# A change to a kernel

A Trainium2 kernel in Tile. Each change is traced through the code before it is run; then its result is given, and at the end why.

## The inputs

From the reference program:

~~~python
kernel_name = 'mk_conv_attn_hybrid_d2_conv_nhwc256_ae8ea6'
~~~

The reference program's inputs, by name, type and shape:

~~~text
x: float32 [4, 32, 96, 256]
L0_conv_t_in_w: float32 [1024, 256]
L0_conv_t_conv_w: float32 [512, 4]
L0_conv_t_conv_b: float32 [512]
L0_conv_t_xproj_w: float32 [48, 512]
L0_conv_t_dt_w: float32 [512, 16]
L0_conv_t_dt_b: float32 [512]
L0_conv_t_A_log: float32 [512, 16]
L0_conv_t_D: float32 [512]
L0_conv_t_out_w: float32 [256, 512]
L0_conv_d_in_w: float32 [1024, 256]
L0_conv_d_conv_w: float32 [512, 4]
L0_conv_d_conv_b: float32 [512]
L0_conv_d_xproj_w: float32 [48, 512]
L0_conv_d_dt_w: float32 [512, 16]
L0_conv_d_dt_b: float32 [512]
L0_conv_d_A_log: float32 [512, 16]
L0_conv_d_D: float32 [512]
L0_conv_d_out_w: float32 [256, 512]
L1_attn_Wt: float32 [256, 32]
L1_attn_Wx: float32 [256, 32]
L1_attn_bh: float32 [32]
L1_attn_Wa: float32 [32, 1]
L1_attn_ba: float32 [1]
L1_ffn_W_gat: float32 [256, 16]
L1_ffn_att_src: float32 [4, 4]
L1_ffn_att_dst: float32 [4, 4]
L1_ffn_b_gat: float32 [16]
L1_ffn_ln_gamma: float32 [16]
L1_ffn_ln_beta: float32 [16]
L1_ffn_W1: float32 [4, 256, 512]
L1_ffn_b1: float32 [4, 512]
L1_ffn_W2: float32 [4, 512, 256]
L1_ffn_b2: float32 [4, 256]
L1_ffn_edge_index: int32 [2, 1048576]
~~~

## The kernel

This version passes the check below. Parts that the changes do not touch are left out, as marked.

~~~python
from contextlib import ExitStack
import concourse.bass as bass
import concourse.tile as tile
from concourse import bass_isa, mybir
from concourse._compat import with_exitstack
F32 = mybir.dt.float32
I32 = mybir.dt.int32
AF = mybir.ActivationFunctionType
ALU = mybir.AluOpType
AX = mybir.AxisListType
PSUM = bass.MemoryType.PSUM
P = 128
B, NV, S, C = 4, 32, 96, 256
TOK = NV * S
M = B * TOK
NT = TOK // P
KC = C // P
DI, DS, DR, DCONV = 512, 16, 16, 4
EC = DI // P
GN_G = 32
T = 384
SG = 4
U_ATT = 32
R_ATT = P // U_ATT
JB = 512
NJ = TOK // JB
HEADS, NEXP, FF = 4, 4, 512
HF = HEADS * NEXP
NE = 1048576
ECH = 4
EW = NE // P // ECH
EU, EG = 64, 2
NH = M // P
SRC_BITS = 14
VALID = 1 << (2 * SRC_BITS)
ROW = HEADS + HF
def mamba_weights(nc, pool, w, name):
    t = {}
    def load(key, shape, ap):
        t[key] = pool.tile(shape, F32, tag=f"{name}_{key}", name=f"{name}_{key}")
        nc.sync.dma_start(t[key], ap)
    load("in", [P, KC, 2 * DI], w["in_wT"].rearrange("(k p) e -> p k e", p=P))
    load("conv", [P, EC, DCONV], w["conv_w"].rearrange("(c p) k -> p c k", p=P))
    load("convb", [P, EC], w["conv_b"])
    load("xproj", [P, EC, DR + 2 * DS], w["xproj_wT"].rearrange("(c p) f -> p c f", p=P))
    load("dt", [DR, DI], w["dt_wT"])
    load("dtb", [P, EC], w["dt_b"])
    load("A", [P, EC, DS], w["A_log"].rearrange("(c p) s -> p c s", p=P))
    load("D", [P, EC], w["D"])
    load("out", [P, EC, C], w["out_wT"].rearrange("(c p) d -> p c d", p=P))
    nc.scalar.activation(t["A"], t["A"], AF.Exp)
    nc.vector.tensor_scalar(t["A"], t["A"], -1.0, None, ALU.mult)
    return t
def mamba_block(nc, pools, w, ident, xin, L):
    wk, st, ps, ps_y = pools
    nseq = T // L
    xc = wk.tile([P, EC, T], F32, tag="xc", name="xc", bufs=2)
    zs = wk.tile([P, EC, T], F32, tag="zs", name="zs", bufs=2)
    for e in range(2 * EC):
        px = ps.tile([P, T], F32, tag="pp", name="px")
        for k in range(KC):
            nc.tensor.matmul(px, w["in"][:, k, e * P:(e + 1) * P], xin[:, k, :],
                             start=(k == 0), stop=(k == KC - 1))
        if e >= EC:
            nc.scalar.activation(zs[:, e - EC, :], px, AF.Silu)
            continue
        acc = xc[:, e, :]
        nc.scalar.activation(acc, px, AF.Identity, bias=w["convb"][:, e:e + 1],
                             scale=w["conv"][:, e, DCONV - 1:DCONV])
        a3 = acc.rearrange("p (q l) -> p q l", l=L)
        p3 = px.rearrange("p (q l) -> p q l", l=L)
        for j in range(1, DCONV):
            nc.vector.scalar_tensor_tensor(
                a3[:, :, j:], p3[:, :, :L - j], w["conv"][:, e, DCONV - 1 - j:DCONV - j],
                a3[:, :, j:], ALU.mult, ALU.add)
        nc.scalar.activation(acc, acc, AF.Silu)
    pd = ps.tile([P, T], F32, tag="pp", name="pd")
    NF = DR + 2 * DS
    for e in range(EC):
        nc.tensor.matmul(pd[:NF, :], w["xproj"][:, e, :], xc[:, e, :],
                         start=(e == 0), stop=(e == EC - 1))
    dbl = wk.tile([NF, T], F32, tag="dbl", name="dbl", bufs=2)
    nc.vector.tensor_copy(dbl, pd[:NF, :])
    dt = wk.tile([P, EC, T], F32, tag="dt", name="dt", bufs=2)
    for e in range(EC):
        pt = ps.tile([P, T], F32, tag="pp", name="pt")
        nc.tensor.matmul(pt, w["dt"][:, e * P:(e + 1) * P], dbl[:DR, :], start=True, stop=True)
        nc.vector.tensor_scalar(dt[:, e, :], pt, w["dtb"][:, e:e + 1], None, ALU.add)
    ua = st.tile([P, EC, T], F32, tag="dB", name="ua")
    ub = st.tile([P, EC, T], F32, tag="h", name="ub")
    nc.scalar.activation(ua, dt, AF.Abs)
    nc.scalar.activation(ua, ua, AF.Exp, scale=-1.0)
    nc.vector.tensor_scalar(ub, ua, 1.0, None, ALU.add)
    nc.vector.scalar_tensor_tensor(ua, ub, 1.0, ua, ALU.subtract, ALU.subtract)
    nc.scalar.activation(ub, ub, AF.Ln)
    nc.vector.tensor_tensor(ub, ub, ua, ALU.subtract)
    nc.vector.scalar_tensor_tensor(dt, dt, 0.0, ub, ALU.max, ALU.add)
    dtu = wk.tile([P, EC, T], F32, tag="dtu", name="dtu", bufs=1)
    nc.vector.tensor_tensor(dtu, dt, xc, ALU.mult)
    py = [ps_y.tile([P, T], F32, tag=f"py{e}", name=f"py{e}") for e in range(EC)]
    for g in range(DS // SG):
        bc = []
        for o, name in ((DR, "bB"), (DR + DS, "bC")):
            t = st.tile([P, SG, T], F32, tag=name, name=name)
            for s in range(SG):
                r = o + g * SG + s
                pb = ps.tile([P, T], F32, tag="pb", name="pb")
                nc.tensor.matmul(pb, ident[:NF, r:r + 1].to_broadcast([NF, P]), dbl,
                                 start=True, stop=True)
                nc.scalar.copy(t[:, s, :], pb)
            bc.append(t)
        for e in range(EC):
            dA = st.tile([P, SG, T], F32, tag="dA", name="dA")
            for s in range(SG):
                nc.scalar.activation(dA[:, s, :], dt[:, e, :], AF.Exp,
                                     scale=w["A"][:, e, g * SG + s:g * SG + s + 1])
            nc.gpsimd.memset(dA.rearrange("p s (q l) -> p (s q) l", l=L)[:, :, 0:1], 0.0)
            dB = st.tile([P, SG, T], F32, tag="dB", name="dB")
            mul = nc.gpsimd if e == EC - 1 else nc.vector
            mul.tensor_tensor(dB, bc[0], dtu[:, e, :].unsqueeze(1).to_broadcast([P, SG, T]),
                              ALU.mult)
            h = st.tile([P, SG, T], F32, tag="h", name="h")
            nc.vector.tensor_tensor_scan(
                h.rearrange("p s t -> p (s t)"), dA.rearrange("p s t -> p (s t)"),
                dB.rearrange("p s t -> p (s t)"), 0.0, ALU.mult, ALU.add)
            nc.vector.tensor_tensor(h, h, bc[1], ALU.mult)
            for s in range(SG):
                nc.tensor.matmul(py[e], ident, h[:, s, :], start=(g == 0 and s == 0),
                                 stop=(g == DS // SG - 1 and s == SG - 1))
    yv = wk.tile([P, EC, T], F32, tag="yv", name="yv", bufs=1)
    for e in range(EC):
        nc.vector.scalar_tensor_tensor(yv[:, e, :], xc[:, e, :], w["D"][:, e:e + 1], py[e],
                                       ALU.mult, ALU.add)
    nc.vector.tensor_tensor(yv, yv, zs, ALU.mult)
    return yv
def layer0(tc, ident, a, x1):
    nc = tc.nc
    with ExitStack() as ctx:
        const = ctx.enter_context(tc.tile_pool(name="l0c", bufs=1))
        xp = ctx.enter_context(tc.tile_pool(name="l0x", bufs=1))
        wk = ctx.enter_context(tc.tile_pool(name="l0w", bufs=1))
        st = ctx.enter_context(tc.tile_pool(name="l0s", bufs=2))
        ps = ctx.enter_context(tc.tile_pool(name="l0p", bufs=2, space=PSUM))
        ps_y = ctx.enter_context(tc.tile_pool(name="l0y", bufs=1, space=PSUM))
        pools = (wk, st, ps, ps_y)
        gavg = const.tile([P, P], F32, tag="gavg", name="gavg")
        nc.sync.dma_start(gavg, a["gavg"])
        eps = const.tile([P, 1], F32, tag="eps", name="eps")
        nc.vector.memset(eps, 1e-5)
        wt = mamba_weights(nc, const, a["t"], "t")
        wd = mamba_weights(nc, const, a["d"], "d")
        for b in range(B):
            xn = xp.tile([P, KC, TOK], F32, tag="xn", name="xn")
            NB = TOK // 512
            stats = wk.tile([P, KC, NB, 6], F32, tag="gst", name="gst")
            mv = wk.tile([P, KC, 2], F32, tag="gmv", name="gmv")
            for k in range(KC):
                nc.sync.dma_start(xn[:, k, :], a["xT"][k * P:(k + 1) * P, b, :])
                for i in range(NB):
                    nc.vector.bn_stats(stats[:, k, i, :], xn[:, k, i * 512:(i + 1) * 512])
                nc.vector.bn_aggr(mv[:, k, :], stats[:, k].rearrange("p n s -> p (n s)"))
            gm = wk.tile([P, KC], F32, tag="gm", name="gm")
            gv = wk.tile([P, KC], F32, tag="gv", name="gv")
            pg = ps.tile([P, T], F32, tag="pp", name="pg")
            nc.tensor.matmul(pg[:, :KC], gavg, mv[:, :, 0], start=True, stop=True)
            nc.vector.tensor_copy(gm, pg[:, :KC])
            nc.vector.tensor_tensor(gv, mv[:, :, 0], gm, ALU.subtract)
            nc.vector.tensor_tensor(gv, gv, gv, ALU.mult)
            nc.vector.tensor_tensor(gv, gv, mv[:, :, 1], ALU.add)
            pg2 = ps.tile([P, T], F32, tag="pp", name="pg2")
            nc.tensor.matmul(pg2[:, :KC], gavg, gv, start=True, stop=True)
            rs = wk.tile([P, KC], F32, tag="rs", name="rs")
            nc.scalar.activation(rs, pg2[:, :KC], AF.Sqrt, bias=eps)
            nc.vector.reciprocal(rs, rs)
            for k in range(KC):
                nc.vector.tensor_scalar(xn[:, k, :], xn[:, k, :], gm[:, k:k + 1], rs[:, k:k + 1],
                                        ALU.subtract, ALU.mult)
            xt = xp.tile([P, KC, S, NV], F32, tag="xt", name="xt")
            nv = T // S
            for i in range(TOK // T):
                yv = mamba_block(nc, pools, wt, ident, xn[:, :, i * T:(i + 1) * T], S)
                for k in range(KC):
                    po = ps.tile([P, T], F32, tag="pp", name="po")
                    for e in range(EC):
                        nc.tensor.matmul(po, wt["out"][:, e, k * P:(k + 1) * P], yv[:, e, :],
                                         start=(e == 0), stop=(e == EC - 1))
                    nc.scalar.copy(xt[:, k, :, i * nv:(i + 1) * nv].rearrange("p s v -> p v s"),
                                   po.rearrange("p (v s) -> p v s", s=S))
            ns = T // NV
            nq = P // NV
            xtf = xt.rearrange("p k s v -> p k (s v)")
            for i in range(TOK // T):
                xr = wk.tile([P, T // P, C], F32, tag="xr", name="xr", bufs=2)
                for q in range(T // P):
                    s0 = i * ns + q * nq
                    nc.sync.dma_start(xr[:, q, :],
                                      a["x"][b, :, s0:s0 + nq, :].rearrange("v s c -> s v c"))
                yv = mamba_block(nc, pools, wd, ident, xtf[:, :, i * T:(i + 1) * T], NV)
                for q in range(T // P):
                    s0 = i * ns + q * nq
                    po = ps.tile([P, T], F32, tag="pp", name="po2")
                    for e in range(EC):
                        nc.tensor.matmul(po[:, :C], yv[:, e, q * P:(q + 1) * P], wd["out"][:, e, :],
                                         start=(e == 0), stop=(e == EC - 1))
                    nc.vector.tensor_tensor(xr[:, q, :], xr[:, q, :], po[:, :C], ALU.add)
                    nc.sync.dma_start(x1[b, :, s0:s0 + nq, :].rearrange("v s c -> s v c"),
                                      xr[:, q, :])
def layer_norm_rows(nc, small, src, dst, eps):
    n = src.shape[1]
    stats = small.tile([P, n, 6], F32, tag="lst", name="lst")
    mv = small.tile([P, n, 2], F32, tag="lmv", name="lmv")
    rs = small.tile([P, n], F32, tag="lrs", name="lrs")
    for i in range(n):
        nc.vector.bn_stats(stats[:, i, :], src[:, i, :])
        nc.vector.bn_aggr(mv[:, i, :], stats[:, i, :])
    nc.scalar.activation(rs, mv[:, :, 1], AF.Sqrt, bias=eps)
    nc.vector.reciprocal(rs, rs)
    for i in range(n):
        nc.vector.tensor_scalar(dst[:, i, :], src[:, i, :], mv[:, i, 0:1], rs[:, i:i + 1],
                                ALU.subtract, ALU.mult)
def attention(tc, ident, a, x1, x2, xn2T, hall, adst):
    nc = tc.nc
    GQ = P // R_ATT
    with ExitStack() as ctx:
        const = ctx.enter_context(tc.tile_pool(name="atc", bufs=1))
        rows = ctx.enter_context(tc.tile_pool(name="atr", bufs=1))
        big = ctx.enter_context(tc.tile_pool(name="atb", bufs=9))
        one = ctx.enter_context(tc.tile_pool(name="ato", bufs=1))
        small = ctx.enter_context(tc.tile_pool(name="ats", bufs=2))
        ps_e = ctx.enter_context(tc.tile_pool(name="ate", bufs=1, space=PSUM))
        ps_t = ctx.enter_context(tc.tile_pool(name="att", bufs=1, space=PSUM))
        ps_v = ctx.enter_context(tc.tile_pool(name="atv", bufs=1, space=PSUM))
        def load(name, shape, ap):
            t = const.tile(shape, F32, tag=name, name=name)
            nc.sync.dma_start(t, ap)
            return t
        wt = load("wt_rep", [P, KC, P], a["wt_rep"].rearrange("(k p) m -> p k m", p=P))
        wx = load("wx_rep", [P, KC, P], a["wx_rep"].rearrange("(k p) m -> p k m", p=P))
        bh = load("bh_rep", [P, 1], a["bh_rep"])
        wa = load("wa_blk", [P, P // (4 * R_ATT), 32], a["wa_blk"])
        ba = load("ba_rep", [P, 1], a["ba_rep"])
        wg = load("wg", [P, KC, HF], a["W_gat"].rearrange("(k p) f -> p k f", p=P))
        asr = load("as_rep", [P, HF], a["as_rep"])
        adr = load("ad_rep", [P, HF], a["ad_rep"])
        eps = const.tile([P, 1], F32, tag="eps1", name="eps1")
        nc.vector.memset(eps, 1e-5)
        def transposed(rows_n):
            out = []
            for k in range(KC):
                t = big.tile([P, TOK], F32, tag="th", name=f"xT{k}")
                for q in range(NT // 4):
                    pt = ps_t.tile([P, JB], F32, tag="pt", name="pt")
                    for i in range(4):
                        nc.tensor.transpose(pt[:, i * P:(i + 1) * P],
                                            rows_n[:, q * 4 + i, k * P:(k + 1) * P], ident)
                    nc.any.tensor_copy(t[:, q * JB:(q + 1) * JB], pt)
                out.append(t)
            return out
        for b in range(B):
            xr = rows.tile([P, NT, C], F32, tag="xr", name="xr")
            src = x1[b].rearrange("v s c -> (v s) c").rearrange("(n p) c -> p n c", p=P)
            for q in range(4):
                n0, n1 = q * NT // 4, (q + 1) * NT // 4
                nc.sync.dma_start(xr[:, n0:n1, :], src[:, n0:n1, :])
            xn = rows.tile([P, NT, C], F32, tag="xnr", name="xnr")
            layer_norm_rows(nc, small, xr, xn, eps)
            xT = transposed(xn)
            krep = one.tile([P, TOK], F32, tag="krep", name="krep")
            qsel = one.tile([P, TOK // R_ATT], F32, tag="qsel", name="qsel")
            for j in range(NJ):
                cols = slice(j * JB, (j + 1) * JB)
                pq = ps_v.tile([P, JB], F32, tag="pv", name="pq")
                for k in range(KC):
                    nc.tensor.matmul(pq, wt[:, k, :], xT[k][:, cols], start=(k == 0),
                                     stop=(k == KC - 1))
                for r in range(R_ATT):
# ... lines 277 to 280 left out
                pk = ps_v.tile([P, JB], F32, tag="pv", name="pk")
                for k in range(KC):
                    nc.tensor.matmul(pk, wx[:, k, :], xT[k][:, cols], start=(k == 0),
                                     stop=(k == KC - 1))
                nc.vector.tensor_scalar(krep[:, cols], pk, bh, None, ALU.add)
            def scores(t, pe, k):
                th = []
                for cg in range(4):
                    tl = big.tile([P, TOK], F32, tag="th", name="th")
                    nc.scalar.activation(
                        tl, krep, AF.Tanh,
                        bias=qsel[:, t * GQ + cg * 8 + k:t * GQ + cg * 8 + k + 1])
                    th.append(tl)
                for j in range(NJ):
                    for cg in range(4):
                        nc.tensor.matmul(pe[cg * 32:(cg + 1) * 32, j, :], wa[:, k, :],
                                         th[cg][:, j * JB:(j + 1) * JB],
                                         start=(k == 0), stop=(k == 7))
            def softmax(pe):
                mx = small.tile([P, 1], F32, tag="mx", name="mx")
                nb = small.tile([P, 1], F32, tag="nb", name="nb")
                sm = small.tile([P, 1], F32, tag="sm", name="sm")
                nc.vector.tensor_reduce(mx, pe, AX.XY, ALU.max)
                nc.vector.tensor_tensor(mx, mx, ba, ALU.add)
                nc.vector.tensor_tensor(nb, ba, mx, ALU.subtract)
                pr = big.tile([P, TOK], F32, tag="th", name="pr")
                nc.scalar.activation(pr.rearrange("p (j x) -> p j x", x=JB), pe, AF.Exp, bias=nb,
                                     accum_out=sm)
                nc.vector.reciprocal(sm, sm)
                return pr, sm
            def weigh(pr, pT, q):
                pt = ps_t.tile([P, JB], F32, tag="pt", name="ptw")
                for i in range(4):
                    n = q * 4 + i
                    nc.tensor.transpose(pt[:, i * P:(i + 1) * P], pr[:, n * P:(n + 1) * P], ident)
                nc.vector.tensor_copy(pT[:, q * JB:(q + 1) * JB], pt)
            def values(t, pT, sm):
                pv = ps_v.tile([P, JB], F32, tag="pv", name="pv")
                for n in range(NT):
                    nc.tensor.matmul(pv[:, :C], pT[:, n * P:(n + 1) * P], xn[:, n, :],
                                     start=(n == 0), stop=(n == NT - 1))
                nc.vector.scalar_tensor_tensor(xr[:, t, :], pv[:, :C], sm, xr[:, t, :],
                                               ALU.mult, ALU.add)
            before = None
            for t in range(NT + 1):
                if t < NT:
                    pe = ps_e.tile([P, NJ, JB], F32, tag="pe", name="pe")
                for k in range(8):
                    if t < NT:
                        scores(t, pe, k)
                    if before is not None:
                        if k == 0:
                            pT = one.tile([P, TOK], F32, tag="pT", name="pT")
# ... lines 334 to 344 left out
            ph = ps_v.tile([P, JB], F32, tag="pv", name="ph")
# ... lines 346 to 351 left out
            tmp = one.tile([P, NT, HF], F32, tag="gtmp", name="gtmp")
# ... lines 353 to 358 left out
def pack_edges(tc, edges, packed, count):
# ... lines 360 to 363 left out
    with tc.tile_pool(name="pack", bufs=2) as p:
        def new(name, dtype=I32):
            return p.tile([P, EW], dtype, tag=name, name=name)
        for c in range(ECH):
# ... lines 368 to 386 left out
            for k in range(nbits):
                d = 1 << k
                mask = new("mask")
                nc.vector.tensor_scalar(mask, move, 31 - k, 31, shl, sar)
                def moved(x, to):
                    go, stay = new("go"), new("stay")
                    nc.vector.tensor_tensor(go, x, mask, ALU.bitwise_and)
                    nc.vector.tensor_tensor(stay, x, go, ALU.bitwise_xor)
                    nc.vector.tensor_tensor(to[:, :EW - d], stay[:, :EW - d], go[:, d:],
                                            ALU.bitwise_or)
                    nc.vector.tensor_scalar(to[:, EW - d:], stay[:, EW - d:], 0, None,
                                            ALU.bitwise_or)
                    return to
# ... lines 400 to 403 left out
def graph_gates(tc, a, hall, adst, tab_s, tab_d, gates):
    nc = tc.nc
    with ExitStack() as ctx:
        const = ctx.enter_context(tc.tile_pool(name="gc", bufs=1))
        def load(name, n):
            t = const.tile([P, n], F32, tag=name, name=name)
            nc.sync.dma_start(t, a[name])
            return t
        bg, lg, lb = load("bg_rep", HF), load("lg_rep", HF), load("lb_rep", HF)
        lanes = load("lanes", P)
        eps = const.tile([P, 1], F32, tag="eps2", name="eps2")
        nc.vector.memset(eps, 1e-5)
        top = const.tile([P, HEADS], F32, tag="top", name="top")
        topa = const.tile([P, HEADS], F32, tag="topa", name="topa")
        nc.vector.tensor_reduce(top, hall[:, :, 0:HEADS].rearrange("p n h -> p h n"), AX.X, ALU.max)
        nc.gpsimd.partition_all_reduce(topa, top, P, bass_isa.ReduceOp.max)
        def leaky(t):
            nc.vector.scalar_tensor_tensor(t, t, 0.2, t, ALU.mult, ALU.max)
        a_d, sh = adst[:, :, 0:HEADS], adst[:, :, HEADS:]
# ... lines 423 to 426 left out
        packed = const.tile([P, ECH, EW], I32, tag="packed", name="packed")
        count = const.tile([P, ECH], F32, tag="count", name="count")
        pack_edges(tc, a["edges"], packed, count)
        most = const.tile([P, ECH], F32, tag="most", name="most")
        nc.gpsimd.partition_all_reduce(most, count, P, bass_isa.ReduceOp.max)
        steps = const.tile([P, ECH], I32, tag="steps", name="steps")
        nc.vector.tensor_copy(steps, most)
        tiles = const.tile([P, NH], F32, tag="tiles", name="tiles")
        nc.vector.tensor_scalar(tiles, lanes[:, :NH], float(P), None, ALU.add)
        acc = const.tile([P, NH, ROW], F32, tag="acc", name="acc")
        def weighted(e, v, feats, n):
            nc.scalar.activation(v[:, :, HF:], e, AF.Exp)
            nc.vector.tensor_tensor(
                v[:, :, :HF].rearrange("p n (h x) -> p n h x", x=NEXP),
                feats.rearrange("p n (h x) -> p n h x", x=NEXP),
                v[:, :, HF:].unsqueeze(3).to_broadcast([P, n, HEADS, NEXP]), ALU.mult)
        es = const.tile([P, NH, HEADS], F32, tag="es", name="es")
# ... lines 444 to 447 left out
        with ExitStack() as lctx:
            p = lctx.enter_context(tc.tile_pool(name="gw", bufs=2))
            ps = lctx.enter_context(tc.tile_pool(name="gp", bufs=1, space=PSUM))
            NQ = NH // 4
            mask_s, mask_l = (1 << SRC_BITS) - 1, P - 1
            shr, band = ALU.logical_shift_right, ALU.bitwise_and
            for c in range(ECH):
                n = nc.values_load(steps[0:1, c:c + 1], min_val=0, max_val=EW)
                with tc.For_i(0, n, EU) as j:
                    pj = packed[:, c, bass.ds(j, EU)]
                    si = p.tile([P, EU], I32, tag="si", name="si")
                    di = p.tile([P, EU], I32, tag="di", name="di")
                    lh = p.tile([P, 2, EU], I32, tag="lh", name="lh")
                    lf = p.tile([P, 2, EU], F32, tag="lf", name="lf")
# ... lines 462 to 466 left out
                    pa = ps.tile([P, 4, JB], F32, tag="pa", name="pa")
                    for g in range(EU // EG):
                        cols = slice(g * EG, (g + 1) * EG)
                        gs = p.tile([P, EG, ROW], F32, tag="gs", name="gs", bufs=6)
                        gd = p.tile([P, EG, 2 * HEADS], F32, tag="gd", name="gd", bufs=6)
# ... lines 472 to 477 left out
                        e = p.tile([P, EG, HEADS], F32, tag="e", name="e")
                        v = p.tile([P, EG, ROW], F32, tag="v", name="v")
# ... lines 480 to 483 left out
                        ol = p.tile([P, EG, P], F32, tag="ol", name="ol")
                        oh = p.tile([P, EG, NH], F32, tag="oh", name="oh")
# ... lines 486 to 491 left out
                        rh = p.tile([P, EG, NH, ROW], F32, tag="rh", name="rh")
# ... lines 493 to 503 left out
        with tc.tile_pool(name="gf", bufs=1) as p:
            def new(name, shape):
                return p.tile(shape, F32, tag=name, name=name)
# ... lines 507 to 510 left out
            nc.vector.tensor_tensor(
                agg.rearrange("p n (h x) -> p n h x", x=NEXP),
                acc[:, :, :HF].rearrange("p n (h x) -> p n h x", x=NEXP),
                den.unsqueeze(3).to_broadcast([P, NH, HEADS, NEXP]), ALU.mult)
            def over_rows(t, row, op):
                nc.vector.tensor_tensor(t, t, row.unsqueeze(1).to_broadcast([P, NH, HF]), op)
            def over_features(t, col, op):
                nc.vector.tensor_tensor(t, t, col.unsqueeze(2).to_broadcast([P, NH, HF]), op)
            over_rows(agg, bg, ALU.add)
# ... lines 520 to 551 left out
def experts(tc, a, x2, xn2T, gates, out):
    nc = tc.nc
    FC = FF // P
    TB = 512
    NQ = TB // P
    with ExitStack() as ctx:
        const = ctx.enter_context(tc.tile_pool(name="fc", bufs=1))
        io = ctx.enter_context(tc.tile_pool(name="fi", bufs=2))
        hp = ctx.enter_context(tc.tile_pool(name="fh", bufs=2))
        ps_h = ctx.enter_context(tc.tile_pool(name="fp", bufs=4, space=PSUM))
        ps_o = ctx.enter_context(tc.tile_pool(name="fo", bufs=4, space=PSUM))
        w1 = const.tile([P, NEXP, KC, FF], F32, tag="w1", name="w1")
        w2 = const.tile([P, NEXP, FC, C], F32, tag="w2", name="w2")
# ... lines 565 to 567 left out
        b1 = const.tile([P, NEXP, FC], F32, tag="b1", name="b1")
        nc.sync.dma_start(b1, a["b1"])
        b2 = const.tile([P, NEXP, C], F32, tag="b2", name="b2")
        nc.sync.dma_start(b2, a["b2_rep"])
        for i in range(M // TB):
            rowsd = slice(i * TB, (i + 1) * TB)
            xt = io.tile([P, KC, TB], F32, tag="xt2", name="xt2")
            nc.sync.dma_start(xt, xn2T[:, :, rowsd].rearrange("k p m -> p k m"))
            y = io.tile([P, NQ, C], F32, tag="y", name="y")
            nc.sync.dma_start(y, x2[rowsd, :].rearrange("(n p) c -> p n c", p=P))
            for e in range(NEXP):
                h = hp.tile([P, FC, TB], F32, tag="h1", name="h1")
                for f in range(FC):
                    ph = ps_h.tile([P, TB], F32, tag="ph", name="ph")
# ... lines 582 to 585 left out
                for q in range(NQ):
                    po = ps_o.tile([P, TB], F32, tag="po", name="po3")
# ... lines 588 to 590 left out
                    o = io.tile([P, C], F32, tag="o", name="o", bufs=3)
# ... lines 592 to 597 left out
def hybrid_kernel(ctx, tc, a, out):
    nc = tc.nc
    dram = ctx.enter_context(tc.tile_pool(name="dram", bufs=1, space=bass.MemoryType.DRAM))
    x1 = dram.tile([B, NV, S, C], F32, tag="x1", name="x1")
    x2 = dram.tile([M, C], F32, tag="x2", name="x2")
    xn2T = dram.tile([KC, P, M], F32, tag="xn2T", name="xn2T")
    tab_s = dram.tile([M, ROW], F32, tag="tab_s", name="tab_s")
    tab_d = dram.tile([M, 2 * HEADS], F32, tag="tab_d", name="tab_d")
    keep = ctx.enter_context(tc.tile_pool(name="keep", bufs=1))
    ident = keep.tile([P, P], F32, tag="ident", name="ident")
    nc.sync.dma_start(ident, a["ident"])
    layer0(tc, ident, a, x1)
    keep2 = ctx.enter_context(tc.tile_pool(name="keep2", bufs=1))
    hall = keep2.tile([P, NH, ROW], F32, tag="hall", name="hall")
    adst = keep2.tile([P, NH, 2 * HEADS], F32, tag="adst", name="adst")
    gates = keep2.tile([P, NH, NEXP], F32, tag="gates", name="gates")
# ... lines 614 to 616 left out
def _layouts(inputs):
# ... lines 618 to 633 left out
    d["lanes"] = np.tile(np.arange(P, dtype=f), (P, 1))
    d["wt_rep"] = np.tile(g["L1_attn_Wt"], (1, R_ATT))
    d["wx_rep"] = np.tile(g["L1_attn_Wx"], (1, R_ATT))
    d["bh_rep"] = np.tile(g["L1_attn_bh"], R_ATT).reshape(P, 1)
    d["ba_rep"] = np.tile(g["L1_attn_ba"], P).reshape(P, 1)
# ... lines 639 to 645 left out
    for k, n in (("as_rep", "att_src"), ("ad_rep", "att_dst"), ("bg_rep", "b_gat"),
                 ("lg_rep", "ln_gamma"), ("lb_rep", "ln_beta")):
        d[k] = np.tile(g[p + n].reshape(1, HF), (P, 1))
    d["b1"] = g[p + "b1"].reshape(NEXP, FF // P, P).transpose(2, 0, 1)
    d["b2_rep"] = np.tile(g[p + "b2"][None], (P, 1, 1))
    d["edges"] = g[p + "edge_index"]
    return {k: np.ascontiguousarray(v) for k, v in d.items()}
def _arguments(ap):
    a = dict(ap)
    for m in "td":
        a[m] = {k[2:]: v for k, v in ap.items() if k.startswith(m + "_")}
    return a
def kernel(**inputs):
# ... lines 659 to 662 left out
    for name, v in _layouts(inputs).items():
        arrays[f"in_{name}"] = v
        ap[name] = nc.dram_tensor(f"in_{name}", v.shape, mybir.dt.from_np(v.dtype),
                                  kind="ExternalInput").ap()
    out = nc.dram_tensor("out_0", (M, C), F32, kind="ExternalOutput").ap()
# ... lines 668 to 672 left out
~~~

## The check

Each version is built for the chip and then run in the instruction-level simulator with its race detector on. The run must end, and the outputs must be finite and agree with the reference within bounds. A version can fail by a data race, a semaphore race, a deadlock, NaN or inf, wrong values, a read of memory that it has not written, or a refusal by the build. The simulator fills memory that was never written with NaN and refuses most reads of bytes that still belong to an earlier tile. Tile gives a tile its slot at its first write; tiles of one tag take their slots in the order in which the code first writes them, while other ready work may be reordered; a deadlock over slots is found when the kernel is built. The race detector takes semaphore waits and drains, with what follows from them, as order. Queue order serves between TensorE's matmuls and transposes, except in the row-tile case below; on another engine it does not order a compute instruction's write after an earlier compute instruction's read, whatever the distance. It also counts as data races, when nothing orders them, two engines on one PSUM bank and 32-partition quadrant, reads included; two matmuls from different row tiles of one tiling mode into one bank and quadrant; and two Pool instructions in which different Q7 cores both read or both write the same 16 partitions, the cores being counted from each operand's start partition. A wait on an engine's compute instruction covers its earlier compute instructions. Most reads of SBUF or PSUM bytes last written under another tensor's name are refused, padding included.

## Change 1, to the kernel above

~~~diff
--- before.py
+++ after.py
@@ -19,7 +19,10 @@
 EC = DI // P
 GN_G = 32
 T = 384
+NF = DR + 2 * DS
 SG = 4
+SP = 2
+EP = 2
 U_ATT = 32
 R_ATT = P // U_ATT
 JB = 512
@@ -37,12 +40,12 @@
 def mamba_weights(nc, pool, w, name):
     t = {}
     def load(key, shape, ap):
-        t[key] = pool.tile(shape, F32, tag=f"{name}_{key}", name=f"{name}_{key}")
+        t[key] = pool.tile(shape, F32, tag=f"w_{key}", name=f"{name}_{key}")
         nc.sync.dma_start(t[key], ap)
     load("in", [P, KC, 2 * DI], w["in_wT"].rearrange("(k p) e -> p k e", p=P))
     load("conv", [P, EC, DCONV], w["conv_w"].rearrange("(c p) k -> p c k", p=P))
     load("convb", [P, EC], w["conv_b"])
-    load("xproj", [P, EC, DR + 2 * DS], w["xproj_wT"].rearrange("(c p) f -> p c f", p=P))
+    load("xproj", [P, EC, NF], w["xproj_wT"].rearrange("(c p) f -> p c f", p=P))
     load("dt", [DR, DI], w["dt_wT"])
     load("dtb", [P, EC], w["dt_b"])
     load("A", [P, EC, DS], w["A_log"].rearrange("(c p) s -> p c s", p=P))
@@ -50,161 +53,223 @@
     load("out", [P, EC, C], w["out_wT"].rearrange("(c p) d -> p c d", p=P))
     nc.scalar.activation(t["A"], t["A"], AF.Exp)
     nc.vector.tensor_scalar(t["A"], t["A"], -1.0, None, ALU.mult)
+    nc.vector.tensor_scalar(t["xproj"], t["xproj"], 0.5, None, ALU.mult)
+    b = t["xproj"][:, :, DR:DR + DS]
+    nc.vector.tensor_scalar(b, b, 0.5, None, ALU.mult)
+    nc.vector.tensor_scalar(t["D"], t["D"], 0.5, None, ALU.mult)
+    nc.vector.tensor_scalar(t["out"], t["out"], 0.5, None, ALU.mult)
     return t
-def mamba_block(nc, pools, w, ident, xin, L):
-    wk, st, ps, ps_y = pools
-    nseq = T // L
-    xc = wk.tile([P, EC, T], F32, tag="xc", name="xc", bufs=2)
-    zs = wk.tile([P, EC, T], F32, tag="zs", name="zs", bufs=2)
-    for e in range(2 * EC):
+def mamba_front(nc, m, w, blk, L):
+    wk, ps = m["wk"], m["ps"]
+    x = blk["x"]
+    dt = wk.tile([P, EC, T], F32, tag="dt", name="dt", bufs=2)
+    blk["dt"], blk["xc"] = dt, []
+    for e in range(EC):
         px = ps.tile([P, T], F32, tag="pp", name="px")
         for k in range(KC):
-            nc.tensor.matmul(px, w["in"][:, k, e * P:(e + 1) * P], xin[:, k, :],
+            nc.tensor.matmul(px, w["in"][:, k, e * P:(e + 1) * P], x(k),
                              start=(k == 0), stop=(k == KC - 1))
-        if e >= EC:
-            nc.scalar.activation(zs[:, e - EC, :], px, AF.Silu)
-            continue
-        acc = xc[:, e, :]
-        nc.scalar.activation(acc, px, AF.Identity, bias=w["convb"][:, e:e + 1],
-                             scale=w["conv"][:, e, DCONV - 1:DCONV])
+        acc = wk.tile([P, T], F32, tag="acc", name="acc", bufs=2)
+        nc.vector.tensor_scalar(acc, px, w["conv"][:, e, DCONV - 1:DCONV],
+                                w["convb"][:, e:e + 1], ALU.mult, ALU.add)
         a3 = acc.rearrange("p (q l) -> p q l", l=L)
         p3 = px.rearrange("p (q l) -> p q l", l=L)
         for j in range(1, DCONV):
             nc.vector.scalar_tensor_tensor(
                 a3[:, :, j:], p3[:, :, :L - j], w["conv"][:, e, DCONV - 1 - j:DCONV - j],
                 a3[:, :, j:], ALU.mult, ALU.add)
-        nc.scalar.activation(acc, acc, AF.Silu)
+        yield
+        xc = wk.tile([P, T], F32, tag="xc", name="xc", bufs=2 * EC)
+        nc.scalar.activation(xc, acc, AF.Tanh, scale=0.5)
+        nc.vector.scalar_tensor_tensor(xc, xc, 1.0, acc, ALU.add, ALU.mult)
+        blk["xc"].append(xc)
+        yield
     pd = ps.tile([P, T], F32, tag="pp", name="pd")
-    NF = DR + 2 * DS
     for e in range(EC):
-        nc.tensor.matmul(pd[:NF, :], w["xproj"][:, e, :], xc[:, e, :],
+        nc.tensor.matmul(pd[:NF, :], w["xproj"][:, e, :], blk["xc"][e],
                          start=(e == 0), stop=(e == EC - 1))
-    dbl = wk.tile([NF, T], F32, tag="dbl", name="dbl", bufs=2)
-    nc.vector.tensor_copy(dbl, pd[:NF, :])
-    dt = wk.tile([P, EC, T], F32, tag="dt", name="dt", bufs=2)
+    dbl = wk.tile([NF, T], F32, tag="dbl", name="dbl", bufs=1)
+    nc.scalar.copy(dbl, pd[:NF, :])
+    blk["bc"] = m["dram"].tile([2 * DS, T], F32, tag="bc", name="bc", bufs=3)
+    nc.sync.dma_start(blk["bc"], dbl[DR:, :])
+    yield
     for e in range(EC):
         pt = ps.tile([P, T], F32, tag="pp", name="pt")
         nc.tensor.matmul(pt, w["dt"][:, e * P:(e + 1) * P], dbl[:DR, :], start=True, stop=True)
         nc.vector.tensor_scalar(dt[:, e, :], pt, w["dtb"][:, e:e + 1], None, ALU.add)
-    ua = st.tile([P, EC, T], F32, tag="dB", name="ua")
-    ub = st.tile([P, EC, T], F32, tag="h", name="ub")
+        yield
+    ua = wk.tile([P, EC, T], F32, tag="ua", name="ua")
+    ub = wk.tile([P, EC, T], F32, tag="ub", name="ub")
     nc.scalar.activation(ua, dt, AF.Abs)
     nc.scalar.activation(ua, ua, AF.Exp, scale=-1.0)
     nc.vector.tensor_scalar(ub, ua, 1.0, None, ALU.add)
     nc.vector.scalar_tensor_tensor(ua, ub, 1.0, ua, ALU.subtract, ALU.subtract)
+    yield
     nc.scalar.activation(ub, ub, AF.Ln)
     nc.vector.tensor_tensor(ub, ub, ua, ALU.subtract)
     nc.vector.scalar_tensor_tensor(dt, dt, 0.0, ub, ALU.max, ALU.add)
-    dtu = wk.tile([P, EC, T], F32, tag="dtu", name="dtu", bufs=1)
-    nc.vector.tensor_tensor(dtu, dt, xc, ALU.mult)
-    py = [ps_y.tile([P, T], F32, tag=f"py{e}", name=f"py{e}") for e in range(EC)]
-    for g in range(DS // SG):
-        bc = []
-        for o, name in ((DR, "bB"), (DR + DS, "bC")):
-            t = st.tile([P, SG, T], F32, tag=name, name=name)
-            for s in range(SG):
-                r = o + g * SG + s
-                pb = ps.tile([P, T], F32, tag="pb", name="pb")
-                nc.tensor.matmul(pb, ident[:NF, r:r + 1].to_broadcast([NF, P]), dbl,
-                                 start=True, stop=True)
-                nc.scalar.copy(t[:, s, :], pb)
-            bc.append(t)
-        for e in range(EC):
-            dA = st.tile([P, SG, T], F32, tag="dA", name="dA")
-            for s in range(SG):
-                nc.scalar.activation(dA[:, s, :], dt[:, e, :], AF.Exp,
-                                     scale=w["A"][:, e, g * SG + s:g * SG + s + 1])
-            nc.gpsimd.memset(dA.rearrange("p s (q l) -> p (s q) l", l=L)[:, :, 0:1], 0.0)
-            dB = st.tile([P, SG, T], F32, tag="dB", name="dB")
-            mul = nc.gpsimd if e == EC - 1 else nc.vector
-            mul.tensor_tensor(dB, bc[0], dtu[:, e, :].unsqueeze(1).to_broadcast([P, SG, T]),
-                              ALU.mult)
-            h = st.tile([P, SG, T], F32, tag="h", name="h")
-            nc.vector.tensor_tensor_scan(
-                h.rearrange("p s t -> p (s t)"), dA.rearrange("p s t -> p (s t)"),
-                dB.rearrange("p s t -> p (s t)"), 0.0, ALU.mult, ALU.add)
-            nc.vector.tensor_tensor(h, h, bc[1], ALU.mult)
-            for s in range(SG):
-                nc.tensor.matmul(py[e], ident, h[:, s, :], start=(g == 0 and s == 0),
-                                 stop=(g == DS // SG - 1 and s == SG - 1))
-    yv = wk.tile([P, EC, T], F32, tag="yv", name="yv", bufs=1)
-    for e in range(EC):
-        nc.vector.scalar_tensor_tensor(yv[:, e, :], xc[:, e, :], w["D"][:, e:e + 1], py[e],
-                                       ALU.mult, ALU.add)
-    nc.vector.tensor_tensor(yv, yv, zs, ALU.mult)
-    return yv
+    yield
+def mamba_back(nc, m, w, ident, blk, L, step):
+    wk, st, ps = m["wk"], m["st"], m["ps"]
+    x, dt = blk["x"], blk["dt"]
+    out = []
+    for e0 in range(0, EC, EP):
+        es = range(e0, e0 + EP)
+        py, dtu, zs = {}, {}, {}
+        for e in es:
+            py[e] = m["ps_y"].tile([P, T], F32, tag=f"py{e - e0}", name="py")
+            dtu[e] = wk.tile([P, T], F32, tag="dtu", name="dtu", bufs=2)
+            nc.gpsimd.tensor_tensor(dtu[e], dt[:, e, :], blk["xc"][e], ALU.mult)
+        for g in range(DS // SG):
+            bc = []
+            for o, name in ((0, "bB"), (DS, "bC")):
+                t = st.tile([P, SG, T], F32, tag=name, name=name)
+                row = blk["bc"][o + g * SG:o + (g + 1) * SG, :]
+                nc.sync.dma_start(t, row.unsqueeze(0).to_broadcast([P, SG, T]))
+                bc.append(t)
+            for e in es:
+                dB = st.tile([P, SG, T], F32, tag="dB", name="dB")
+                nc.gpsimd.tensor_tensor(dB, bc[0], dtu[e].unsqueeze(1).to_broadcast([P, SG, T]),
+                                        ALU.mult)
+                for s0 in range(0, SG, SP):
+                    dA = m["dA"][m["turn"] % 2]
+                    m["turn"] += 1
+                    for s in range(SP):
+                        i = g * SG + s0 + s
+                        nc.scalar.activation(
+                            dA[:, s * T:(s + 1) * T].rearrange("p (q l) -> p q l", l=L)[:, :, 1:],
+                            dt[:, e, :].rearrange("p (q l) -> p q l", l=L)[:, :, 1:],
+                            AF.Exp, scale=w["A"][:, e, i:i + 1])
+                    h = st.tile([P, SP, T], F32, tag="h", name="h", bufs=3)
+                    nc.vector.tensor_tensor_scan(
+                        h.rearrange("p s t -> p (s t)"), dA[:, :SP * T],
+                        dB[:, s0:s0 + SP, :].rearrange("p s t -> p (s t)"), 0.0,
+                        ALU.mult, ALU.add)
+                    nc.vector.tensor_tensor(h, h, bc[1][:, s0:s0 + SP, :], ALU.mult)
+                    for s in range(SP):
+                        i = g * SG + s0 + s
+                        nc.tensor.matmul(py[e], ident, h[:, s, :], start=(i == 0),
+                                         stop=(i == DS - 1))
+                step()
+        for e in es:
+            pz = ps.tile([P, T], F32, tag="pp", name="pz")
+            for k in range(KC):
+                nc.tensor.matmul(pz, w["in"][:, k, DI + e * P:DI + (e + 1) * P], x(k),
+                                 start=(k == 0), stop=(k == KC - 1))
+            zs = wk.tile([P, T], F32, tag="zs", name="zs", bufs=2)
+            nc.scalar.activation(zs, pz, AF.Tanh, scale=0.5)
+            nc.vector.scalar_tensor_tensor(zs, zs, 1.0, pz, ALU.add, ALU.mult)
+            yv = wk.tile([P, T], F32, tag="yv", name="yv", bufs=EC + 1)
+            nc.vector.scalar_tensor_tensor(yv, blk["xc"][e], w["D"][:, e:e + 1], py[e],
+                                           ALU.mult, ALU.add)
+            nc.vector.tensor_tensor(yv, yv, zs, ALU.mult)
+            out.append(yv)
+    return out
 def layer0(tc, ident, a, x1):
     nc = tc.nc
     with ExitStack() as ctx:
         const = ctx.enter_context(tc.tile_pool(name="l0c", bufs=1))
-        xp = ctx.enter_context(tc.tile_pool(name="l0x", bufs=1))
         wk = ctx.enter_context(tc.tile_pool(name="l0w", bufs=1))
         st = ctx.enter_context(tc.tile_pool(name="l0s", bufs=2))
         ps = ctx.enter_context(tc.tile_pool(name="l0p", bufs=2, space=PSUM))
         ps_y = ctx.enter_context(tc.tile_pool(name="l0y", bufs=1, space=PSUM))
-        pools = (wk, st, ps, ps_y)
+        ps_a = ctx.enter_context(tc.tile_pool(name="l0a", bufs=1, space=PSUM))
+        dram = ctx.enter_context(tc.tile_pool(name="l0d", bufs=1, space=bass.MemoryType.DRAM))
+        m = {"wk": wk, "st": st, "ps": ps, "ps_y": ps_y, "dram": dram, "turn": 0}
+        m["dA"] = [ps_a.tile([P, -(-SP * T // 512) * 512], F32, tag=f"dA{i}", name=f"dA{i}") for i in range(2)]
         gavg = const.tile([P, P], F32, tag="gavg", name="gavg")
         nc.sync.dma_start(gavg, a["gavg"])
         eps = const.tile([P, 1], F32, tag="eps", name="eps")
         nc.vector.memset(eps, 1e-5)
-        wt = mamba_weights(nc, const, a["t"], "t")
-        wd = mamba_weights(nc, const, a["d"], "d")
+        gm = const.tile([P, KC, B], F32, tag="gm", name="gm")
+        gr = const.tile([P, KC, B], F32, tag="gr", name="gr")
+        HB = TOK // 2
+        NB = HB // 512
         for b in range(B):
-            xn = xp.tile([P, KC, TOK], F32, tag="xn", name="xn")
-            NB = TOK // 512
-            stats = wk.tile([P, KC, NB, 6], F32, tag="gst", name="gst")
             mv = wk.tile([P, KC, 2], F32, tag="gmv", name="gmv")
+            gv = wk.tile([P, KC], F32, tag="gv", name="gv")
             for k in range(KC):
-                nc.sync.dma_start(xn[:, k, :], a["xT"][k * P:(k + 1) * P, b, :])
-                for i in range(NB):
-                    nc.vector.bn_stats(stats[:, k, i, :], xn[:, k, i * 512:(i + 1) * 512])
-                nc.vector.bn_aggr(mv[:, k, :], stats[:, k].rearrange("p n s -> p (n s)"))
-            gm = wk.tile([P, KC], F32, tag="gm", name="gm")
-            gv = wk.tile([P, KC], F32, tag="gv", name="gv")
+                stats = wk.tile([P, 2, NB, 6], F32, tag="gst", name="gst")
+                for i in range(2):
+                    xs = st.tile([P, SG * T], F32, tag="dB", name="xs")
+                    nc.sync.dma_start(xs, a["xT"][k * P:(k + 1) * P, b, i * HB:(i + 1) * HB])
+                    for j in range(NB):
+                        nc.vector.bn_stats(stats[:, i, j, :], xs[:, j * 512:(j + 1) * 512])
+                nc.vector.bn_aggr(mv[:, k, :], stats.rearrange("p i n s -> p (i n s)"))
             pg = ps.tile([P, T], F32, tag="pp", name="pg")
             nc.tensor.matmul(pg[:, :KC], gavg, mv[:, :, 0], start=True, stop=True)
-            nc.vector.tensor_copy(gm, pg[:, :KC])
-            nc.vector.tensor_tensor(gv, mv[:, :, 0], gm, ALU.subtract)
+            nc.vector.tensor_copy(gm[:, :, b], pg[:, :KC])
+            nc.vector.tensor_tensor(gv, mv[:, :, 0], gm[:, :, b], ALU.subtract)
             nc.vector.tensor_tensor(gv, gv, gv, ALU.mult)
             nc.vector.tensor_tensor(gv, gv, mv[:, :, 1], ALU.add)
             pg2 = ps.tile([P, T], F32, tag="pp", name="pg2")
             nc.tensor.matmul(pg2[:, :KC], gavg, gv, start=True, stop=True)
-            rs = wk.tile([P, KC], F32, tag="rs", name="rs")
-            nc.scalar.activation(rs, pg2[:, :KC], AF.Sqrt, bias=eps)
-            nc.vector.reciprocal(rs, rs)
-            for k in range(KC):
-                nc.vector.tensor_scalar(xn[:, k, :], xn[:, k, :], gm[:, k:k + 1], rs[:, k:k + 1],
-                                        ALU.subtract, ALU.mult)
-            xt = xp.tile([P, KC, S, NV], F32, tag="xt", name="xt")
-            nv = T // S
-            for i in range(TOK // T):
-                yv = mamba_block(nc, pools, wt, ident, xn[:, :, i * T:(i + 1) * T], S)
+            nc.scalar.activation(gr[:, :, b], pg2[:, :KC], AF.Sqrt, bias=eps)
+        nc.vector.reciprocal(gr, gr)
+        ns, nv, nq = T // NV, T // S, P // NV
+        NBLK = TOK // T
+        xt = [dram.tile([KC, P, NV, S], F32, tag="xt", name="xt", bufs=2) for _ in range(B)]
+        weights = {}
+        def begin(b, way, i):
+            blk = {"b": b, "way": way, "i": i, "L": S if way == "t" else NV}
+            if i == 0:
+                weights[way] = mamba_weights(nc, const, a[way], way)
+                for t in m["dA"]:
+                    nc.vector.memset(
+                        t[:, :SP * T].rearrange("p (q l) -> p q l", l=blk["L"])[:, :, 0:1], 0.0)
+            xin = wk.tile([P, KC, T], F32, tag="xin", name="xin", bufs=3)
+            blk["w"] = weights[way]
+            if way == "t":
+                for k in range(KC):
+                    nc.sync.dma_start(xin[:, k, :], a["xT"][k * P:(k + 1) * P, b, i * T:(i + 1) * T])
+                    nc.vector.tensor_scalar(xin[:, k, :], xin[:, k, :], gm[:, k, b:b + 1],
+                                            gr[:, k, b:b + 1], ALU.subtract, ALU.mult)
+                blk["x"] = lambda k: xin[:, k, :]
+            else:
+                for k in range(KC):
+                    nc.sync.dma_start(xin[:, k, :].rearrange("p (v s) -> p v s", s=ns),
+                                      xt[b][k, :, :, i * ns:(i + 1) * ns])
+                blk["x"] = lambda k: xin[:, k, :].rearrange("p (v s) -> p s v", s=ns)
+            yield blk
+            yield from mamba_front(nc, m, blk["w"], blk, blk["L"])
+        def end(blk, yv):
+            b, i, w = blk["b"], blk["i"], blk["w"]
+            if blk["way"] == "t":
                 for k in range(KC):
                     po = ps.tile([P, T], F32, tag="pp", name="po")
                     for e in range(EC):
-                        nc.tensor.matmul(po, wt["out"][:, e, k * P:(k + 1) * P], yv[:, e, :],
+                        nc.tensor.matmul(po, w["out"][:, e, k * P:(k + 1) * P], yv[e],
                                          start=(e == 0), stop=(e == EC - 1))
-                    nc.scalar.copy(xt[:, k, :, i * nv:(i + 1) * nv].rearrange("p s v -> p v s"),
-                                   po.rearrange("p (v s) -> p v s", s=S))
-            ns = T // NV
-            nq = P // NV
-            xtf = xt.rearrange("p k s v -> p k (s v)")
-            for i in range(TOK // T):
-                xr = wk.tile([P, T // P, C], F32, tag="xr", name="xr", bufs=2)
-                for q in range(T // P):
-                    s0 = i * ns + q * nq
-                    nc.sync.dma_start(xr[:, q, :],
-                                      a["x"][b, :, s0:s0 + nq, :].rearrange("v s c -> s v c"))
-                yv = mamba_block(nc, pools, wd, ident, xtf[:, :, i * T:(i + 1) * T], NV)
-                for q in range(T // P):
-                    s0 = i * ns + q * nq
-                    po = ps.tile([P, T], F32, tag="pp", name="po2")
-                    for e in range(EC):
-                        nc.tensor.matmul(po[:, :C], yv[:, e, q * P:(q + 1) * P], wd["out"][:, e, :],
-                                         start=(e == 0), stop=(e == EC - 1))
-                    nc.vector.tensor_tensor(xr[:, q, :], xr[:, q, :], po[:, :C], ALU.add)
-                    nc.sync.dma_start(x1[b, :, s0:s0 + nq, :].rearrange("v s c -> s v c"),
-                                      xr[:, q, :])
+                    xo = wk.tile([P, T], F32, tag="xo", name="xo", bufs=2)
+                    nc.scalar.copy(xo, po)
+                    nc.sync.dma_start(xt[b][k, :, i * nv:(i + 1) * nv, :],
+                                      xo.rearrange("p (v s) -> p v s", s=S))
+                return
+            for q in range(T // P):
+                s0 = i * ns + q * nq
+                xr = wk.tile([P, C], F32, tag="xr", name="xr", bufs=3)
+                nc.sync.dma_start(xr, a["x"][b, :, s0:s0 + nq, :].rearrange("v s c -> s v c"))
+                po = ps.tile([P, T], F32, tag="pp", name="po2")
+                for e in range(EC):
+                    nc.tensor.matmul(po[:, :C], yv[e][:, q * P:(q + 1) * P], w["out"][:, e, :],
+                                     start=(e == 0), stop=(e == EC - 1))
+                nc.vector.tensor_tensor(xr, xr, po[:, :C], ALU.add)
+                nc.sync.dma_start(x1[b, :, s0:s0 + nq, :].rearrange("v s c -> s v c"), xr)
+        order = [(b, way, i) for b in range(B) for way in "td" for i in range(NBLK)]
+        ahead = None
+        for n, key in enumerate(order):
+            if ahead is None:
+                ahead = begin(*key)
+                blk = next(ahead)
+            for _ in ahead:
+                pass
+            now, ahead = blk, None
+            if n + 1 < len(order) and (key[1], order[n + 1][1]) != ("t", "d"):
+                ahead = begin(*order[n + 1])
+                blk = next(ahead)
+            yv = mamba_back(nc, m, now["w"], ident, now, now["L"],
+                            lambda: next(ahead, None) if ahead is not None else None)
+            end(now, yv)
 def layer_norm_rows(nc, small, src, dst, eps):
     n = src.shape[1]
     stats = small.tile([P, n, 6], F32, tag="lst", name="lst")
~~~

### Trace

1. The hunks, in order.
 - Constants: `NF`, `SP = 2`, `EP = 2`.
 - `mamba_weights`: tag changes from `{name}_{key}` to `w_{key}`, so both directions share one tag in pool `l0c` (`bufs=1`). New 0.5 scalings of `xproj`, its B columns, `D` and `out`.
 - `mamba_front`: a generator with tags `pp`, `acc`, `xc` (8), `dt` (2), `dbl` (1), `ua`, `ub`, and DRAM `bc` (3).
 - `mamba_back`: tags `pp`, `py0`/`py1`, `dtu`, `bB`, `bC`, `dB`, `h` (3), `zs`, `yv` (5), and PSUM `dA`; `step()` advances the generator.
 - `layer0`: pool `l0a` for `dA0`/`dA1`, statistics ahead of the blocks, DRAM `xt` (2), functions `begin` and `end`, and a loop that prefetches one block.

2. PSUM count. `pp` holds 384 fp32 = 1536 B, padded to one bank, two buffers: 2 banks. `py0` and `py1`: 2 banks. `dA` holds ceil(768/512)*512 = 1024 fp32 = 4096 B, 2 banks, two tiles: 4. The sum is 8 of 8, so it fits exactly.

3. SBUF. Weights come to about 15.5 KB per partition. `l0w` has dt 12288, acc 3072, xc 12288, dbl 1536, ua+ub 12288, dtu 3072, zs 3072, yv 7680, xin 9216, xo 3072 and xr 3072, about 71 KB. `l0s` has bB+bC 24576, dB 12288 and h 9216, about 46 KB. This is far below the roughly 208 KiB that the Trainium skill's SBUF page gives as usable.

4. Do the halvings agree? `(tanh(a/2)+1)*a` is 2·silu(a), so `xc` is doubled. `xproj` × 0.5 restores `dbl`. `dtu = dt*xc` is doubled, and the extra 0.5 on columns 16..31 (B) cancels that. `D` × 0.5 cancels it in the skip term. `zs` is doubled and `out` × 0.5 cancels that. The arithmetic agrees with the old version.

5. Engines for `dA`. It now lies in PSUM, and Pool cannot reach PSUM. The memset has moved to `nc.vector.memset`, ScalarE writes the fp32 exponentials, and the scan reads `dA` from PSUM with `dB` from SBUF, one PSUM tensor input. The new Pool instructions read `dt`, `xc`, `bc[0]`, `dtu`, all in SBUF. These operands are legal by the PSUM page.

6. Are the zero columns of `dA` right? For "t", L = 96 and the zeros are at 0, 96, 192, ...; the activations write only `[:, :, 1:]`. For "d", L = 32 and the zeros are at every multiple of 32. At t to d the loop does not prefetch, so the memset follows the last "t" block. At d to t the memset comes early, but multiples of 96 are multiples of 32, already zero for "d". Later, positions 32 and 64 are rewritten by the "t" activations. No stale value survives in either direction.

7. Statistics: HB = 1536 = SG*T, so `xs` matches the `dB` tag's size; NB = 3; `stats` flattens to 36 values and `bn_aggr` covers both halves. `gm` and `gr` are written for every b before any `begin`.

8. DRAM: `bc` has 32 rows, and its rows 0..15 and 16..31 are read as `o + g*SG`, last slice 28..32. `xt[b]` is written for all 8 "t" blocks (NBLK = 3072/384 = 8, nv = 4, 32 rows of v) before the "d" blocks read it. The readers of `xt[0]` are in earlier code than the first write of `xt[2]`.

9. The loop by hand. n = 0: `begin(0,t,0)` loads "t" weights; `begin(0,t,1)` is started ahead. n = 7 is (0,t,7), next (0,d,0): the pair is ("t","d"), no prefetch. `end` runs fully before `begin(0,d,0)` writes the "d" weights, so the shared `w_*` slots are released by earlier code. This transition closes.

10. n = 15 is (0,d,7), next (1,t,0). The pair is ("d","t"), which the condition `(key[1], order[n + 1][1]) != ("t", "d")` lets through. So `ahead = begin(*order[n + 1])` runs before `mamba_back` of (0,d,7). With `i == 0`, `next(ahead)` executes `weights[way] = mamba_weights(...)`, which writes new `w_in`, `w_A`, `w_D`, `w_out` tiles. Each tag has one slot, held by the "d" tile. The current block keeps the old handles through `now["w"]`. Does it still read them? Yes: `scale=w["A"][:, e, i:i + 1]`, the `pz` matmul on `w["in"][:, k, DI + e * P:...]`, `w["D"]`, and `end`'s `w["out"]`, all later in the code.

11. Could reordering save this? The new loads wait for the release of the old tiles. Other ready work may go first, so the "d" readers might run ahead of the loads. The question is whether any of those readers depends on the new block. `w_A` alone does not show it: its exponentials need `dt`, `dA` and the old `A`.

12. Tag `pp` does connect them. `step()` is inside `for e in es`, so each half of `mamba_back` makes DS//SG * EP = 4*2 = 8 steps before its `pz` tiles. The first step enters `mamba_front` for (1,t,0) and traces `px = ps.tile(... tag="pp")` with its matmul on the new `w["in"]`. Each e takes two steps, so the 8 steps trace all four `px` writes. Only then come `pz` for e = 0 and 1 of (0,d,7), also tag `pp`.

13. Following that cycle: `px` of (1,t,0) cannot be written until the new `w_in` is loaded. The new `w_in` needs the slot of the "d" `w_in`, released only after all its readers, among them the `pz` matmuls for e = 0..3 of (0,d,7). `pz` is a later `pp` tile than `px`, and tiles of one tag are first written in code order, so `pz` waits for `px`. A second `pp` buffer does not help, since the order itself holds `pz` back. The chain closes on itself: px, w_in load, pz, px.

14. Remaining places, briefly. Within one direction, `weights` is not reloaded, so the `pp` order is harmless there: each px is evacuated before its yield, and every pz or po before the next. `xc` has 8 = 2*EC slots, `dt` 2, and `xin` 3, enough for a current and a prefetched block. `x(k)` in "d" gives a three-dimensional moving operand of 12*32 = 384 columns for a 384-column output; counts agree, and the Trainium skill does not say more on the shape form.

15. Weighing: space, arithmetic, engine access and zero columns close. The fault is the prefetch across d to t with single-slot shared weight tags, met at the first such boundary (b = 0 to b = 1) and on every schedule, because the `pp` order fixes it. The forecast is a deadlock over slots found when the kernel is built. A small remaining risk is an earlier build refusal over the "d" moving operand's shape.

Verdict before the run: it deadlocks (chance of passing: 4 in 100).

### Result

The version deadlocked.

~~~text
DeadlockException: Deadlock detected!
Tile t_in_6913 (needed by I-6914, InstDMACopy from kernel.py::44) is waiting for a slot of tag 'w_in' of pool 'l0c' (bufs=1); all of that tag's slots are held by d_in_3722.
Tile t_out_6929 (needed by I-6930, InstDMACopy from kernel.py::44) is waiting for a slot of tag 'w_out' of pool 'l0c' (bufs=1); all of that tag's slots are held by d_out_3738.
Tile d_convb_10762 (needed by I-10763, InstDMACopy from kernel.py::44) is waiting for a slot of tag 'w_convb' of pool 'l0c' (bufs=1); all of that tag's slots are held by t_convb_6917.
Tile d_conv_10760 (needed by I-10761, InstDMACopy from kernel.py::44) is waiting for a slot of tag 'w_conv' of pool 'l0c' (bufs=1); all of that tag's slots are held by t_conv_6915.
Tile d_xproj_10764 (needed by I-10765, InstDMACopy from kernel.py::44) is waiting for a slot of tag 'w_xproj' of pool 'l0c' (bufs=1); all of that tag's slots are held by t_xproj_6919.
Tile d_dt_10766 (needed by I-10767, InstDMACopy from kernel.py::44) is waiting for a slot of tag 'w_dt' of pool 'l0c' (bufs=1); all of that tag's slots are held by t_dt_6921.
Tile d_dtb_10768 (needed by I-10769, InstDMACopy from kernel.py::44) is waiting for a slot of tag 'w_dtb' of pool 'l0c' (bufs=1); all of that tag's slots are held by t_dtb_6923.
Tile xin_7814 (needed by I-7815, InstDMACopy from kernel.py::224) is waiting for a slot of tag 'xin' (without tag= or offset=, a tile's tag is its name) of pool 'l0w' (bufs=3); all of that tag's slots are held by xin_6472, xin_6939, xin_7382.
Tile xr_11276 (needed by I-11277, InstDMACopy from kernel.py::251) is waiting for a slot of tag 'xr' (without tag= or offset=, a tile's tag is its name) of pool 'l0w' (bufs=3); all of that tag's slots are held by xr_7355, xr_7364, xr_7373.
Tile d_A_10770 (needed by I-10771, InstDMACopy from kernel.py::44) is waiting for a slot of tag 'w_A' of pool 'l0c' (bufs=1); all of that tag's slots are held by t_A_6925.
[cut]
~~~

## Trying a fix

Steps 10 to 13 found this: `t_in_6913` waits for the one `w_in` slot held by `d_in_3722`, and `t_out_6929` for `w_out` held by `d_out_3738`. The repair must trace the old direction's readers first, so prefetch has to stay within one direction.

~~~diff
--- before.py
+++ after.py
@@ -265,5 +265,5 @@
                 pass
             now, ahead = blk, None
-            if n + 1 < len(order) and (key[1], order[n + 1][1]) != ("t", "d"):
+            if n + 1 < len(order) and key[1] == order[n + 1][1]:
                 ahead = begin(*order[n + 1])
                 blk = next(ahead)
~~~

At every change of direction, `mamba_back` and `end` are now traced before `begin` reloads the weights, so the old `pz` tiles no longer stand behind a new `px`. Prefetch remains for seven of eight blocks per direction. No tile is added, so PSUM stays at 8 banks and SBUF is unchanged. The remaining risk is a fault that the build's stop hid, such as the strided "d" operand or values; the layouts and scalings agree by hand. Chance of passing: 88 in 100.

The patched version passed the check.

The patched version passes, which confirms the forecast and shows that no hidden fault failed the check; it was not run on a chip. The patch cures the fault. It gives up the prefetch at the three d-to-t boundaries and keeps the other prefetches and the shared tags. "The repair must trace the old direction's readers first" is too strong: by the code, `mamba_weights` could instead take a tag per direction.

## Why change 1 failed

The deciding rule is from the check's text: a slot is taken at first write, and tiles of one tag are first written in code order, while only other ready work may be reordered. So a ready `pz` cannot pass a `px` that waits. Before the change, `tag=f"{name}_{key}"` gave each direction its own slots, `layer0` loaded both sets once ahead of its loop, and no block was traced under another.

On a chip. The build stops while the instructions are being ordered, so no program exists and nothing reaches a chip.

The trace in hindsight. The trace's forecast was right, and steps 10 to 13 decided it. The recount agrees: 4*2 = 8 steps per half, two per e, so four `px` tiles. The message bears out step 11's caution about `w_A`: `t_A_6925` did get its slot, while `w_in` and `w_out` stayed held. The doubt in step 15 about the "d" moving operand's shape is settled by the patched version, which keeps that view and passes. Neither the trace nor the try rested on left-out lines.

To carry over. When a change prefetches the next block's work under the current one and reloads one-slot tiles there, list the current block's later readers of the old tiles and check whether a shared tag or a dependency orders any of them behind work that needs the new ones.
